# A change to a kernel

A Trainium2 kernel in Tile for eight cores. Each change is traced through the code before it is run; then its result is given, and at the end why.

## The reference

~~~python
import numpy as np
import jax
import jax.numpy as jnp
def _softmax(x, axis=-1):
    return jax.nn.softmax(x, axis=axis)
def _gelu(x):
    return jax.nn.gelu(x, approximate=True)
def _silu(x):
    return jax.nn.silu(x)
def _sigmoid(x):
    return jax.nn.sigmoid(x)
def _layernorm(x, axis=-1, eps=1e-05):
    m = jnp.mean(x, axis=axis, keepdims=True)
    v = jnp.var(x, axis=axis, keepdims=True)
    return (x - m) / jnp.sqrt(v + eps)
def _scatter_add(tgt, idx, src, axis=0):
    return tgt.at[idx].add(src)
def _segment_sum(src, seg, n):
    return jax.ops.segment_sum(src, seg, n)
kernel_name = 'mk_rec_standalone_d1_rec_r8_078547'
def setup_float32(seed: int=0):
    np.random.seed(seed)
    _w = jnp.asarray
    def _rec_inputs():
        import jax
        import jax.numpy as jnp
        _rk = jax.random.key(0)
        r_inputs = -4.11716e-05 + 1 * jax.random.normal(jax.random.fold_in(_rk, 1), (2048, 64, 256), jnp.float32)
        return r_inputs
    r_inputs = _rec_inputs()
    def _L0_rec_setup():
        import jax, jax.numpy as jnp
        import numpy as np
        B, N, D = (1024, 64, 256)
        key = jax.random.key(0)
        inputs = jax.random.normal(key, (B, N, D), dtype=jnp.float32)
        return {'inputs': inputs}
    _L0_rec_all = _L0_rec_setup()
    _L0_rec_in = {k: v for k, v in _L0_rec_all.items() if k in ()}
    del _L0_rec_all
    return {'r_inputs': r_inputs}
def reference_float32(r_inputs):
    import jax
    import jax.numpy as jnp
    def _L0_rec_ref(inputs):
        import jax, jax.numpy as jnp
        import numpy as np
        B, N, D = (1024, 64, 256)
        Z = jnp.einsum('bnd,bmd->bnm', inputs, inputs)
        n = inputs.shape[1]
        li, lj = jnp.tril_indices(n, k=-1)
        return Z[:, li, lj]
    y = _L0_rec_ref(r_inputs)
    return y
_drawn_inputs = setup_float32
def setup_float32(seed=0):
    import zlib
    import numpy as np
    out = dict(_drawn_inputs(seed))
    spreads = {}
    factors = {}
    for name, (base, spread) in spreads.items():
        noise = np.random.default_rng([zlib.crc32(name.encode()), seed]).standard_normal(out[name].shape)
        drawn = base * np.exp(spread * noise) if base else spread * noise
        out[name] = jnp.asarray(drawn.astype(out[name].dtype))
    for name, factor in factors.items():
        out[name] = (out[name] * factor).astype(out[name].dtype)
    return out
def setup_inputs():
    return {k: jnp.asarray(v).astype(jnp.bfloat16) for k, v in setup_float32(0).items()}
def reference(**inputs):
    out = reference_float32(**{k: v.astype(jnp.float32) for k, v in inputs.items()})
    return jax.tree.map(lambda v: v.astype(jnp.bfloat16), out)
~~~

## The kernel

This version passes the check below.

~~~python
import numpy as np
from concourse import mybir
import concourse.bass as bass
from concourse.ordered_engine_set import OrderedEngineSet
from concourse.libnrt import PhysicalAddress, get_dma_mask_from_physical, logical_to_physical_core_id
BF = mybir.dt.bfloat16
F32 = mybir.dt.float32
SP = mybir.EngineType.SP
PE = mybir.EngineType.PE
POOL = mybir.EngineType.Pool
NB = 9
NU = 2 * NB
LONE = NU - 1
OWN_U = 8
OWN_B = OWN_U // 2
OWN0 = 112 * LONE + 16
PARTS = [(2 * k, 2 * k + 2, 0, 112) for k in range(5)] + [(10, 11, 0, 112), (11, 12, 0, 112)]
PARTS += [(12, 14, 64, 112), (12, 14, 0, 64), (14, 16, 64, 112), (14, 15, 0, 64), (15, 16, 0, 64)]
PARTS += [(16, 17, 64, 112), (17, 18, 96, 112), (16, 17, 0, 64)]
RING = 6
FILL = 12
AHEAD = 4
EDGES = [0, 276, 861, 1431, 2016]
HSEG = 195
HORD = [2, 0, 1]
CW = 3 * HSEG
def input_shard_spec():
    return {}
def _segments():
    segs = [[] for _ in range(4)]
    for i in range(1, 64):
        o = i * (i - 1) // 2
        j = 0
        while j < i:
            cg = max(c for c in range(4) if EDGES[c] <= o + j)
            h, e0 = divmod(o + j - EDGES[cg], HSEG)
            e = min(i, EDGES[cg] + (h + 1) * HSEG - o, EDGES[cg + 1] - o)
            segs[cg].append((cg, h, e0, i, j, e))
            j = e
    for t in segs:
        t.sort(key=lambda v: HORD.index(v[1]))
    order, busy = [], [0.0] * 4
    while any(segs):
        cg = min((c for c in range(4) if segs[c]), key=lambda c: busy[c])
        v = segs[cg].pop(0)
        busy[cg] += max(25.0, 2 * (v[5] - v[4]) * 0.52)
        order.append(v)
    last = [max(n for n, v in enumerate(order) if v[1] == h) for h in range(3)]
    return order, last
def _part(u, rank):
    slot = 16 * (7 - rank)
    return next(i for i, (u0, u1, p0, p1) in enumerate(PARTS) if u0 <= u < u1 and p0 <= slot < p1)
def _row(u):
    return 112 * u - 96 * (u == LONE)
def _phys(arm, rank):
    return logical_to_physical_core_id(arm.logical - arm.logical % 8 + rank, arm.node_id_4, trn_type="TRN2")
def _split(mask, n):
    bits = [b for b in range(16) if mask >> b & 1]
    per = len(bits) // n
    return [sum(1 << b for b in bits[i * per : (i + 1) * per]) for i in range(n)]
def kernel(tc, ins, outs):
    nc = tc.nc
    x, out = ins["r_inputs"], outs[0]
    order, last_of = _segments()
    perm = [(n % 2) * 32 + n // 2 for n in range(64)]
    sel_np = np.zeros((128, 2, 64), np.float32)
    for c in range(2):
        for j in range(64):
            sel_np[c * 64 + perm[j], c, j] = 1.0
    sel_dram = nc.inline_tensor(sel_np.reshape(128, 128).astype(mybir.dt.np(BF)))
    pid = nc.sync.partition_id()
    others = pid != 0
    is0 = pid == 0
    is1 = pid == 1
    one = nc.tensor.partition_id() == 1
    blocks, zlast = one + NB, one + (NB + 1)
    aone = nc.scalar.partition_id() == 1
    with (
        tc.sbuf_pool(name="sb", bufs=1) as sb,
        tc.psum_pool(name="ps", bufs=1) as ps,
    ):
        sel = sb.tile([128, 2, 64], BF, name="sel")
        X = [sb.tile([128, 4, 512], BF, name=f"X{k}") for k in range(RING)]
        XT = [sb.tile([128, 4, 4, 2, 32, 2], BF, name=f"XT{k}") for k in range(2)]
        zs = sb.tile([128, 64, 2, 2, 4], BF, name="zs")
        ot = [sb.tile([128, 2, CW], BF, name=f"ot{k}") for k in range(NB)]
        land = [sb.tile([112, 2, 2016], BF, name=f"land{k}") for k in range(NB)]
        junk = sb.tile([128, 4], BF, name="junk")
        warm = sb.tile([128, 512], BF, name="warm")
        pg = [ps.tile([128, 4, 8, 64], F32, name=f"pg{k}") for k in range(2)]
        po = pg[1][:, 0:3].rearrange("p h (c e) m -> p h c (e m)", c=2)
        xl = [tc.alloc_semaphore(f"xl{j}") for j in range(2 * NU)]
        gsem, psem, osem = (tc.alloc_semaphore(n) for n in ("gsem", "psem", "osem"))
        tready = [[tc.alloc_semaphore(f"tready{h}{s}") for s in range(2)] for h in range(2)]
        zready = [tc.alloc_semaphore(f"zready{h}") for h in range(2)]
        vsem = tc.alloc_semaphore("vsem")
        asem = tc.alloc_semaphore("asem")
        wsem = tc.alloc_semaphore("wsem")
        ssem = tc.alloc_semaphore("ssem")
        done = {(osem, k + 2): [ot[k]] for k in range(NB - 1)}
        done[(osem, NB + 2)] = [ot[NB - 1], sel, zs, warm, junk] + pg + X + XT
        with tc.tile_critical(done=done):
            nc.scalar.dma_start(out=sel[:].rearrange("p c j -> p (c j)"), in_=sel_dram[:]).then_inc(ssem, 16)
            nc.vector.memset(warm[:], 1.0).then_inc(wsem, 1)
            nc.vector.memset(pg[1][:, 0:3], 0.0).then_inc(vsem, NB)
            nc.vector.memset(junk[:, 0:1], 0.0).then_inc(zready[1], 1)
            nc.vector.memset(junk[:, 1:2], 0.0).then_inc(osem, 1)
            vpid = nc.vector.partition_id()
            full, vone = (vpid != 0) * 16, vpid == 1
            def transpose(u, count):
                for s2 in range(2):
                    nc.vector.wait_ge(xl[2 * u + s2], count)
                    if u >= 2:
                        nc.vector.wait_ge(gsem, 2 * (u - 2) + s2 + 1)
                    tin = X[u % RING][:].rearrange("p (c s) (h b e) -> p s c h b e", s=2, h=2, b=4)
                    tout = XT[u % 2][:].rearrange("p b (c s) h r e -> p s c h b (r e)", s=2)
                    nc.vector.transpose(tout[:, s2].bitcast(F32), tin[:, s2].bitcast(F32)).then_inc(tready[u % 2][s2], 1)
            def evacuate(copy, h, g0, g1):
                return copy(zs[:, :, h, :, g0:g1].rearrange("p m s g -> p g s m"), pg[h][:, g0:g1, 0:2, :])
            for u in range(LONE):
                transpose(u, 16 if u < OWN_U else full)
            for k in (NB - 2, NB - 1):
                if k == NB - 1:
                    nc.vector.wait_ge(gsem, 4 * NB - 2)
                    evacuate(nc.vector.tensor_copy, 0, 2, 4).then_inc(vsem, 1)
                    with nc.vector.If(vone):
                        transpose(LONE, 16)
                        nc.vector.wait_ge(gsem, 4 * NB)
                        evacuate(nc.vector.tensor_copy, 1, 2, 4).then_inc(vsem, 1)
                nc.vector.wait_ge(psem, 3 * k + 2)
                cp = nc.vector.tensor_copy(
                    ot[k][:, :, HSEG * HORD[1] : HSEG * HORD[1] + HSEG], po[:, HORD[1], :, 0:HSEG]
                )
                if k == NB - 2:
                    nc.vector.wait_ge(asem, 1)
                    cp = nc.vector.memset(junk[:, 3:4], 0.0)
                cp.then_inc(osem, 1)
            def gram(half, s2):
                t = XT[half]
                for st in range(8):
                    cb, par = divmod(st, 2)
                    for c in range(2):
                        for g in range(4):
                            a = t[32 * g : 32 * g + 32, cb, 2 * c + s2, :, :, par].rearrange("p h r -> p (h r)")
                            mm = nc.tensor.matmul(
                                pg[half][64 * c : 64 * c + 64, g, s2, :], a, a,
                                start=(st == 0), stop=(st == 7),
                            )
                mm.then_inc(gsem, 1)
            def rows():
                for n, (cg, h, o, a, j0, j1) in enumerate(order):
                    mm = nc.tensor.matmul(
                        po[32 * cg : 32 * cg + 16, h, :, o : o + j1 - j0],
                        zs[:, perm[a]].rearrange("p a b c -> p (a b c)"),
                        sel[:, :, j0:j1],
                        start=True, stop=True,
                    )
                    if n in last_of:
                        mm.then_inc(psem, 1)
            nc.tensor.wait_ge(wsem, 1)
            for _ in range(FILL):
                nc.tensor.matmul(pg[0][:, 0], warm[:, 0:128], warm[:], start=True, stop=True)
            with nc.Fori(0, 2, engines=OrderedEngineSet([PE]), head_slot={PE: 0}) as turn, nc.tensor.If(turn > 0):
                nc.tensor.wait_ge(ssem, 16)
                with nc.tensor.Fori(1, NB + 1) as j:
                    nc.tensor.wait_ge(zready[0], j)
                    nc.tensor.wait_ge(tready[0][0], j)
                    gram(0, 0)
                    with nc.tensor.If(j > 1):
                        nc.tensor.wait_ge(zready[1], j)
                        nc.tensor.wait_ge(vsem, j)
                        rows()
                    nc.tensor.wait_ge(tready[0][1], j)
                    gram(0, 1)
                    with nc.tensor.If(j < blocks):
                        nc.tensor.matmul(pg[1][:, 3], warm[:, 0:128], warm[:], start=True, stop=True)
                        nc.tensor.wait_ge(osem, j)
                        for s2 in range(2):
                            nc.tensor.wait_ge(tready[1][s2], j)
                            gram(1, s2)
            nc.tensor.wait_ge(zready[1], zlast)
            nc.tensor.wait_ge(vsem, zlast)
            rows()
            nc.scalar.wait_ge(wsem, 1)
            nc.scalar.copy(junk[:, 2:3], warm[:, 0:1]).then_inc(zready[0], 1)
            for k in range(NB):
                if k < NB - 1:
                    for h in range(2):
                        nc.scalar.wait_ge(gsem, 4 * k + 2 * h + 2)
                        evacuate(nc.scalar.copy, h, 0, 4).then_inc(zready[h], 1)
                else:
                    nc.scalar.wait_ge(gsem, 4 * NB - 2)
                    evacuate(nc.scalar.copy, 0, 0, 2).then_inc(zready[1], 1)
                    with nc.scalar.If(aone):
                        nc.scalar.wait_ge(gsem, 4 * NB)
                        evacuate(nc.scalar.copy, 1, 0, 2).then_inc(zready[1], 1)
                for n, h in enumerate(HORD):
                    if k >= NB - 2 and n == 1:
                        continue
                    nc.scalar.wait_ge(psem, 3 * k + n + 1)
                    cp = nc.scalar.copy(ot[k][:, :, HSEG * h : HSEG * h + HSEG], po[:, h, :, 0:HSEG])
                cp.then_inc(asem if k == NB - 2 else osem, 1)
            def load(u, rows, flag):
                for s2 in range(2):
                    n = 2 * u + s2
                    if u >= RING:
                        nc.sync.wait_ge(tready[u % 2][s2], ((u - RING) // 2 + 1) * flag)
                    if n >= AHEAD:
                        nc.sync.wait_ge(xl[n - AHEAD], 16 * flag)
                    half = rows[:, 4 * s2 : 4 * s2 + 4].rearrange("c g (r h) d -> (g r) c (h d)", h=2)
                    dst = X[u % RING][:].rearrange("p (c s) f -> s p c f", s=2)
                    nc.sync.dma_start(out=dst[s2], in_=half).then_inc(xl[n], 16)
            with nc.sync.If(others):
                for u in range(LONE):
                    load(u, x[bass.ds((7 - pid) * 16 + _row(u), 16)].rearrange("(c b) a d -> c b a d", b=8), others)
                with nc.sync.If(is1):
                    r = _row(LONE) + 96
                    load(LONE, x[r : r + 16].rearrange("(c b) a d -> c b a d", b=8), is1)
            with nc.sync.If(is0):
                for u in range(OWN_U):
                    k, h = divmod(u, 2)
                    rows = x[OWN0 + 32 * k : OWN0 + 32 * k + 32].rearrange("(c b) a d -> c b a d", b=16)
                    load(u, rows[:, 8 * h : 8 * h + 8], is0)
        with tc.collective(
            replica_groups=[list(range(8))], sems=len(PARTS), shared_outs=[l[:] for l in land]
        ) as cc:
            for arm in tc.SwitchCoreId([POOL]):
                rank = arm.logical % 8
                to = _phys(arm, 0)
                pa = PhysicalAddress.from_phys(to)
                if rank == 0:
                    cc.wait_entry_barrier(synchronizes=[])
                    bits = [get_dma_mask_from_physical(_phys(arm, r), to).bit_count() for r in range(8)]
                    for sem, (u0, u1, p0, p1) in zip(cc.sems, PARTS):
                        n = (u1 - u0) * sum(bits[r] for r in range(1, 8) if p0 <= 16 * (7 - r) < p1)
                        cc.wait_inc(sem, n, acquire=[land[u0 // 2][p0:p1, u0 % 2 : u0 % 2 + u1 - u0]])
                    continue
                masks = _split(get_dma_mask_from_physical(_phys(arm, rank), to), 8)
                for u in range(NU if rank == 1 else LONE):
                    k, h = divmod(u, 2)
                    tr = []
                    for t, m in enumerate(masks):
                        c, p = divmod(2 * t, 8)
                        d = 16 * (7 - rank) + 8 * c + p
                        dst = land[k][d : d + 2, h]
                        sem = cc.sems[_part(u, rank)].sem
                        pieces = []
                        for cg in range(4):
                            e0, e1 = EDGES[cg : cg + 2]
                            q = 32 * cg + 8 * h + p
                            to_row = bass.Dst(dst[:, e0:e1], rid=pa.rid, pnc=pa.pnc, write_sem=sem)
                            pieces.append(([ot[k][q : q + 2, c, 0 : e1 - e0]], [to_row]))
                        tr.append(bass.RemoteDMATransfer(dma_engine_mask=m, pieces=pieces))
                    cc.remote_dma_fused(tr)
        with tc.manual_schedule(engines={SP}), tc.If(is0):
            for k, (u0, u1, p0, p1) in enumerate(PARTS):
                cuts = [(u0, u1, p0, p1)]
                if k == len(PARTS) - 1:
                    cuts = [(u0, u1, p0, 48), (u0, u1, 48, p1)]
                elif u1 - u0 == 2 and p0 == 0:
                    cuts = [(u0, u0 + 1, p0, p1), (u0 + 1, u1, p0, p1)]
                for a, b, p0, p1 in cuts:
                    rows = out[_row(a) : _row(a) + 112 * (b - a), :].rearrange("(h p) e -> p h e", p=112)
                    nc.sync.dma_start(out=rows[p0:p1], in_=land[a // 2][p0:p1, a % 2 : a % 2 + b - a])
                if k < OWN_B:
                    r = OWN0 + 32 * k
                    for cg in range(4):
                        e0, e1 = EDGES[cg : cg + 2]
                        nc.sync.dma_start(
                            out=out[r : r + 32, e0:e1].rearrange("(c q) e -> q c e", c=2),
                            in_=ot[k][32 * cg : 32 * cg + 16, :, 0 : e1 - e0],
                        )
~~~

## The check

Each version is built for the chip and then run in the instruction-level simulator with its race detector on. The run must end, and the outputs must be finite and agree with the reference within bounds. A version can fail by a data race, a semaphore race, a deadlock, NaN or inf, wrong values, a read of memory that it has not written, or a refusal by the build. The simulator fills memory that was never written with NaN and refuses most reads of bytes that still belong to an earlier tile. Tile gives a tile its slot at its first write; tiles of one tag take their slots in the order in which the code first writes them, while other ready work may be reordered; a deadlock over slots is found when the kernel is built.

## Change 1, to the kernel above

~~~diff
--- before.py
+++ after.py
@@ -14,9 +14,10 @@
 OWN_U = 8
 OWN_B = OWN_U // 2
 OWN0 = 112 * LONE + 16
-PARTS = [(2 * k, 2 * k + 2, 0, 112) for k in range(5)] + [(10, 11, 0, 112), (11, 12, 0, 112)]
-PARTS += [(12, 14, 64, 112), (12, 14, 0, 64), (14, 16, 64, 112), (14, 15, 0, 64), (15, 16, 0, 64)]
-PARTS += [(16, 17, 64, 112), (17, 18, 96, 112), (16, 17, 0, 64)]
+PARTS = [(0, 2, 0, 112), (2, 4, 0, 112)]
+PARTS += [v for u in (4, 6, 8, 10) for v in ((u, u + 2, 64, 112), (u, u + 2, 0, 64))]
+PARTS += [v for u in (12, 14) for v in ((u, u + 2, 64, 112), (u, u + 1, 0, 64), (u + 1, u + 2, 0, 64))]
+PARTS += [(16, 17, 64, 96), (16, 18, 96, 112), (16, 17, 0, 64)]
 RING = 6
 FILL = 12
 AHEAD = 4
@@ -253,16 +254,17 @@
                         tr.append(bass.RemoteDMATransfer(dma_engine_mask=m, pieces=pieces))
                     cc.remote_dma_fused(tr)
         with tc.manual_schedule(engines={SP}), tc.If(is0):
-            for k, (u0, u1, p0, p1) in enumerate(PARTS):
+            for u0, u1, p0, p1 in PARTS:
                 cuts = [(u0, u1, p0, p1)]
-                if k == len(PARTS) - 1:
+                if u0 == NU - 2 and p0 == 0:
                     cuts = [(u0, u1, p0, 48), (u0, u1, 48, p1)]
-                elif u1 - u0 == 2 and p0 == 0:
+                elif u1 - u0 == 2 and p0 == 0 and u0 != 4:
                     cuts = [(u0, u0 + 1, p0, p1), (u0 + 1, u1, p0, p1)]
                 for a, b, p0, p1 in cuts:
                     rows = out[_row(a) : _row(a) + 112 * (b - a), :].rearrange("(h p) e -> p h e", p=112)
                     nc.sync.dma_start(out=rows[p0:p1], in_=land[a // 2][p0:p1, a % 2 : a % 2 + b - a])
-                if k < OWN_B:
+                k = u0 // 2
+                if k < OWN_B and p0 == 0:
                     r = OWN0 + 32 * k
                     for cg in range(4):
                         e0, e1 = EDGES[cg : cg + 2]
~~~

### Trace

1. The hunks in order.
 - Hunk 1 rewrites `PARTS`, the (u0, u1, p0, p1) rectangles of the `land` tiles. It drives `sems=len(PARTS)`, the counts of `cc.wait_inc`, `_part`, and the output stores.
 - Hunk 2a replaces the enumeration index in the store loop by plain tuples.
 - Hunk 2b changes which parts are cut: the test becomes `u0 == NU - 2 and p0 == 0`, and `u0 != 4` is added to the other test.
 - Hunk 2c derives `k = u0 // 2` and gates core 0's own stores by `p0 == 0`.
 - No PSUM bank, pool tag or tile shape is touched.

2. The list itself. Indices 0 and 1 are (0,2,0,112) and (2,4,0,112). Indices 2 to 9 are, for u = 4, 6, 8, 10, (u,u+2,64,112) then (u,u+2,0,64). Indices 10 to 12 are (12,14,64,112), (12,13,0,64), (13,14,0,64). Indices 13 to 15 are the same for 14. Indices 16 to 18 are (16,17,64,96), (16,18,96,112), (16,17,0,64). That is 19 parts against 15 before. The kernel allocates 36 `xl` semaphores, 3 of `gsem, psem, osem`, 4 `tready`, 2 `zready` and 4 more, which is 49. With 19 for the collective that is 68. The Trainium skill's overview gives 256 semaphores per core, of which some are reserved, and the four extra should fit even beside Tile's own.

3. Does each remote write find exactly one part? The slot is `16 * (7 - rank)`: rank 1 has 96, rank 2 has 80, rank 3 has 64, ranks 4 to 7 have 48 down to 0. For u = 5, rank 2: slot 80 matches (4,6,64,112). For u = 13, rank 6: slot 16 misses (12,13,0,64) because 13 < 13 is false, and matches (13,14,0,64). For u = 16: rank 1 misses 64..96 and matches (16,18,96,112), ranks 2 and 3 match (16,17,64,96), ranks 4 to 7 match (16,17,0,64). For u = 17 only rank 1 sends, by `NU if rank == 1 else LONE`, and it matches (16,18,96,112). Every sender has one part, so `next(...)` never runs dry.

4. Do the wait counts agree? `n = (u1 - u0) * sum(bits[r] ...)`. For (4,6,64,112) it is 2 times the bits of ranks 1, 2, 3, and these ranks send u = 4 and u = 5. For (13,14,0,64) it is one unit from ranks 4 to 7. For (16,18,96,112) it is 2 times `bits[1]`, and rank 1 sends u = 16 and u = 17 on that semaphore. All counts are met and none is exceeded, so no deadlock follows here.

5. Do the acquires name the landed bytes? `land[u0 // 2][p0:p1, u0 % 2 : u0 % 2 + u1 - u0]` gives `land[6][0:64, 1:2]` for (13,14,0,64) and `land[8][96:112, 0:2]` for (16,18,96,112). The sender's `dst = land[k][d : d + 2, h]` for u = 17 is k = 8, h = 1, d from 96 to 110. The acquire covers it. The landing side closes.

6. Core 0's own stores. `k = u0 // 2` with `k < OWN_B and p0 == 0` is true for (0,2,0,112), (2,4,0,112), (4,6,0,64) and (6,8,0,64), giving k = 0, 1, 2, 3, once each. (4,6,64,112) and (6,8,64,112) have p0 = 64 and are skipped. The rows are 1920..1952, 1952..1984, 1984..2016 and 2016..2048, since `OWN0 = 112 * 17 + 16 = 1920`. No own block is lost or doubled by the gate.

7. The store cuts of middle parts. (4,6,0,64) stays whole by `u0 != 4`: `_row(4)` = 448, rows 448..672 viewed as h = 2, p = 112, partitions 0..64 from `land[2][0:64, 0:2]`. That places u = 4 at 448 and u = 5 at 560, which equals `_row(5)`. (8,10,0,64) is cut into (8,9,0,64) and (9,10,0,64), with rows from 896 and 1008. (13,14,0,64) has one unit, `land[6][0:64, 1:2]`, rows from 1456. These close.

8. The last parts. (16,17,0,64) has `u0 == 16` and p0 = 0, so it is cut into 0..48 and 48..64 at row 1792. (16,17,64,96) stores rows 1856..1888. For (16,18,96,112), p0 is 96, so neither cut applies and a = 16, b = 18. Does a two-unit view fit units 16 and 17?

9. The store is `rows = out[_row(a) : _row(a) + 112 * (b - a), :]`, which is `out[1792:2016]`, viewed as (h p) with p = 112. `rows[96:112]` covers rows 1888..1904 for h = 0 and 1792 + 112 + 96 = 2000 up to 2016 for h = 1. The slice is in bounds and both sides are [16, 2, 2016], so the build has no shape ground to refuse it. But `_row(17)` is 112 * 17 - 96 = 1808, not 1904: `return 112 * u - 96 * (u == LONE)`. Unit 17's data came from `r = _row(LONE) + 96`, which is 1904..1920. The removed part (17,18,96,112) used base 1808 and partitions 96..112, hence 1904..1920. The merged part puts these rows at 2000..2016.

10. Does any other store reach 1904..1920? (14,16,...) ends at row 1792. Unit 16 covers 1792..1904 by its three parts. Own blocks start at 1920. No store names 1904..1920, so these 16 output rows are never written on core 0, the only core under `tc.If(is0)` that stores. Unwritten memory is NaN in the simulator, so the output holds NaN on every schedule.

11. The second effect: rows 2000..2016 belong to own block k = 2 (1984..2016), stored after (4,6,0,64), and are now written again from unit 17. Is that a race? The Trainium skill's DMA page says two DMAs on one queue are not ordered by the queue. Both are `nc.sync.dma_start` outside `tile_critical`, where Tile tracks write-after-write on the tensor and can insert the wait. Whether `manual_schedule` keeps that tracking for `out` is not in the printed lines. If it does, these rows are finite and wrong, since x rows 1904..1920 differ from 2000..2016.

12. Ranking. The unwritten rows 1904..1920 are certain on every order of events, and rows 2000..2016 hold another batch's values. A race report over the double write is possible but depends on tracking. The forecast is a run that ends with NaN in 16 output rows. Wrong values come next, should the output buffer start finite, then a race.

Verdict before the run: it produces NaN or inf (chance of passing: 3 in 100).

### Result

The version gave wrong values.

~~~text
AssertionError: relative error 1.538417e-01 > 2e-2
assert 0.1538416739504054 < 0.02
~~~

## Trying a fix

Steps 9 to 11 found the fault in the merged (16, 18, 96, 112). If rows 1904..1920 stayed zero and 2000..2016 held another batch's values, the relative error is about sqrt((16 + 2 * 16) / 2048) = 0.153, near the message's 0.1538. Splitting only the store at `_row(17)` keeps the merged part.

~~~diff
--- before.py
+++ after.py
@@ -259,5 +259,5 @@
                 if u0 == NU - 2 and p0 == 0:
                     cuts = [(u0, u1, p0, 48), (u0, u1, 48, p1)]
-                elif u1 - u0 == 2 and p0 == 0 and u0 != 4:
+                elif u1 - u0 == 2 and (p0 == 0 and u0 != 4 or u1 == NU):
                     cuts = [(u0, u0 + 1, p0, p1), (u0 + 1, u1, p0, p1)]
                 for a, b, p0, p1 in cuts:
~~~

The part (16, 18, 96, 112) becomes two stores: unit 16 to rows 1888..1904 and unit 17, with base 1808, to rows 1904..1920. Own block 2 is then written once and every output row has one store. Semaphores, announced counts and acquires stay as traced, and both stores read inside the acquired rectangle. The new risk is one more DMA on the sync queue; a hidden ordering fault remains possible but looks unlikely. Chance of passing: 93 in 100.

The patched version passed the check.

The pass confirms that storing the two units separately is enough, and bears out that unit 17's placement was the failure; the patched version was not run on a chip. That unwritten rows read as zero rests on the size of the error alone. The patch cures the fault. It gives up only the single merged store: the 19 parts and the merged semaphore count for units 16 and 17 stay. The code shows no other place to mend.

## Why change 1 failed

The deciding rule comes from the access pattern in the code: an `(h p)` view with p = 112 puts its second unit exactly 112 rows after its first. `_row` breaks that pitch for `LONE`, whose base is 16 rows after `_row(16)`. Before the change the lone unit was a part of its own, so its base was taken from `_row(17)` and no view spanned both units.

The deciding rule is address arithmetic in the code, so a chip would misplace the rows too.

The trace in hindsight. Steps 8 to 10 found the real fault with right row numbers; the weighing in step 12 chose the wrong symptom. It rests on step 10: "Unwritten memory is NaN in the simulator, so the output holds NaN on every schedule." That stretched the check's stated rule on never-written memory to the kernel's output buffer. The message shows a finite relative error, so those rows held finite values. The printed text alone did not exempt outputs.

The printed code did show one consequence that needs no fill rule: unit 17's values are directed at rows of own block 2, which another store also writes. Step 11 saw this, and step 12 ranked it second. A forecast weighing both would have put wrong values closer to NaN.

Step 11's possible race was not reported. What orders the two stores is not shown, and the patched version has no such double write. The counts in steps 2 to 7 stand on recount.

To carry over. When a change merges two output stores into one view with a fixed row pitch, compute the first row of every unit in the view, above all a unit whose base is special, as `_row` makes `LONE`. Then list which rows no store names and which are named twice.
